# A change to a kernel

A Trainium2 kernel in raw Bass. Each change is traced through the code before it is run; then its result is given, and at the end why.

## The inputs

From the reference program:

~~~python
kernel_name = 'mk_prb_d1_jaxref_r8_db2e30'
~~~

The reference program's inputs, by name, type and shape:

~~~text
L0_attn_x: float32 [32, 256, 128]
L0_attn_ln1_g: float32 [128]
L0_attn_ln1_b: float32 [128]
L0_attn_ln2_g: float32 [128]
L0_attn_ln2_b: float32 [128]
L0_attn_rms_in_w: float32 [128]
L0_attn_Wq: float32 [128, 128]
L0_attn_Wk: float32 [128, 128]
L0_attn_Wv: float32 [128, 256]
L0_attn_conv_q_w: float32 [128, 4]
L0_attn_conv_k_w: float32 [128, 4]
L0_attn_conv_v_w: float32 [256, 4]
L0_attn_Wa: float32 [128, 4]
L0_attn_dt_bias: float32 [4]
L0_attn_A_log: float32 [4]
L0_attn_Wb: float32 [128, 4]
L0_attn_Wg: float32 [128, 256]
L0_attn_o_norm_w: float32 [64]
L0_attn_Wo: float32 [256, 128]
L0_attn_W2: float32 [128, 128]
L0_attn_b2: float32 [128]
L0_ffn_shared_up: float32 [2, 64, 128]
L0_ffn_shared_down: float32 [2, 128, 64]
L0_ffn_routed_up: float32 [16, 64, 128]
L0_ffn_routed_down: float32 [16, 128, 64]
L0_ffn_router_w: float32 [16, 128]
~~~

## The kernel

This version passes the check below. Parts that the changes do not touch are left out, as marked.

~~~python
from contextlib import ExitStack
import concourse.bass as bass
from concourse import mybir
F32 = mybir.dt.float32
BF16 = mybir.dt.bfloat16
ALU = mybir.AluOpType
ACT = mybir.ActivationFunctionType
AX = mybir.AxisListType
P = 128
T = 256
SEQ = 4
N = SEQ * T
TILES = N // P
HALF = 512
C = 32
NC_SEQ = T // C
NCH = N // C
H = 4
KD = 32
VD = 64
# ... lines 21 to 43 left out
def step_at(r, i, groups):
    s = NSTEPS * r + i - BEHIND
    return divmod(s, NSTEPS) if 0 <= s < groups * NSTEPS else None
def _jobs(groups):
# ... lines 48 to 50 left out
    def steps(r, places):
        mixed.extend(("up", *step_at(r, i, groups)) for i in places if step_at(r, i, groups))
# ... lines 53 to 58 left out
    for r in range(groups + 1):
# ... lines 60 to 68 left out
        if r == groups:
# ... lines 70 to 77 left out
        dense += [("pairs", r, q) for q in range(4)]
        dense += [("qkv", r, b, hf) for b in (2, 3) for hf in range(2)]
        if r + 1 < groups:
            features(r + 1)
        dense += [("mergeX", r)]
        if r + 1 < groups:
# ... lines 84 to 89 left out
def build(nc, x, consts, sel_in, wproj_in, wup_in, wdown_in, wo_in, w2_in, router_in, vecs_in, rowb_in,
          out, scr_a, scr_t):
    groups = x.shape[0] // N
    ctx = ExitStack()
    with ctx:
        def sb(name, shape, dt=F32):
            return ctx.enter_context(nc.sbuf_tensor(name, shape, dt))
        class Signal:
            def __init__(self, name, per, first=0):
                self.sem = ctx.enter_context(nc.semaphore(name))
                self.per, self.first = per, first
            def at(self, g, k):
                return g * self.per + (self.first + k)
# ... lines 103 to 135 left out
        fromst = sb("fromst", [P, NCH, C])
# ... lines 137 to 172 left out
        vtok = sb("vtok", [P, NCH, VD])
        egend = sb("egend", [P, NCH])
        state = sb("state", [P, SEQ, VD])
# ... lines 176 to 193 left out
        at, at_turned = am, brow[:, :, :]
# ... lines 195 to 214 left out
        dense, mixed = _jobs(groups)
# ... lines 216 to 233 left out
        rstd1_ready = Signal("rstd1_ready", 1)
        xn_ready = Signal("xn_ready", 1)
        xs_ready = Signal("xs_ready", 1)
        xx2_ready = Signal("residual_sum_ready", 1)
        xres_loaded = Signal("x_again_loaded", 16)
        hsq_ready = Signal("hsq_ready", 2)
        rms_ready = Signal("rms_ready", 1)
        hn_ready = Signal("hn_ready", 1)
        er_ready = Signal("router_exp_ready", 1)
        gate_ready = Signal("gate_ready", 1)
        gate_stored = Signal("gate_stored", 16)
        gate_loaded = [Signal(f"gates{n}_loaded", 32 * len(ROUTED) // DEPTH) for n in range(DEPTH)]
        hid_ready = Signal("hidden_gated", len(ROUTED))
        zexp_ready = Signal("zexp_ready", 2)
        gb_ready = Signal("decay_beta_ready", 1)
        conv_ready = Signal("conv_ready", 4)
        act_ready = Signal("act_ready", 4)
        sq_ready = Signal("qk_squares_ready", 2)
        rl2_ready = Signal("qk_scale_ready", 2)
        kq_ready = Signal("kq_ready", 2)
        mcum_ready = Signal("mcum_ready", 1)
        mask_ready = Signal("masked_decay_ready", 2)
        at_ready = Signal("at_ready", 4)
        at_stored = Signal("at_stored", 16)
        lane_ready = Signal("lanes_loaded", 64)
        inv_ready = Signal("inverse_ready", 1)
        inv_stored = Signal("inverse_stored", 16)
        tt_loaded = Signal("tt_loaded", 64)
        ttb_ready = Signal("ttb_ready", 1)
        at_turned_ready = Signal("at_turned_ready", 1)
        inv_turned_ready = Signal("inverse_turned_ready", 1)
        scaled_ready = Signal("scaled_kq_ready", 3)
        kcol_ready = Signal("kcol_ready", 1)
        pt_ready = Signal("pt_ready", 1)
        down_done = Signal("down_done", 2 * BLKS)
        y_evac = Signal("ffn_added", 2, 1)
        s_ready = Signal("state_ready", 1 + NC_SEQ)
        ks_full = Signal("ks_full", NC_SEQ)
        r_ready = Signal("resid_ready", NC_SEQ)
        d_full = Signal("delta_full", NC_SEQ)
        d_ready = Signal("delta_ready", NC_SEQ)
        o_full = Signal("o_full", NC_SEQ)
        o_ready = Signal("o_ready", NC_SEQ)
        ds_full = Signal("state_sum_full", NC_SEQ)
        osq_ready = Signal("o_squares_ready", NC_SEQ)
        oms_ready = Signal("o_mean_ready", NC_SEQ)
        orr_ready = Signal("o_scale_ready", NC_SEQ)
        oT_ready = Signal("oT_ready", NC_SEQ)
        og_ready = Signal("og_ready", NC_SEQ)
        stats2 = Signal("stats2_ready", 1)
        rstd2_ready = Signal("rstd2_ready", 1)
        h2_ready = Signal("h2_ready", 1)
        def bank(g, name, *rest):
            return ps[:, bank_at[(name, g, *rest)][0], :]
        def room(g, name, *rest):
            job = (name, g, *rest)
            b, n = bank_at[job]
            assert ahead[b].pop(0) == job, job
            return free[b].sem, n + 1
        def filled(g, name, *rest):
            return full[bank_at[(name, g, *rest)][0]].sem
        def full_of(g, name, *rest):
            b, n = bank_at[(name, g, *rest)]
            return full[b].sem, n + 1
        def emptied(g, name, *rest):
            return free[bank_at[(name, g, *rest)][0]].sem
        def copied(g, name, *rest):
            b, n = bank_at[(name, g, *rest)]
# ... lines 302 to 317 left out
        def step(r, i):
            return step_at(r, i, groups)
        def hid_at(p, n):
            return (p * NSTEPS + n) % DEPTH
        last_p = groups - 1
        block = ctx.enter_context(nc.Block())
        @block.sync
        def _(sp):
# ... lines 326 to 362 left out
                    .then_inc(xres_loaded.sem, 16)
            def store_gate(g):
                sp.wait_ge(*copied(g, "gateT"))
                sp.dma_start(gate_scr[g % 2].rearrange("e t n -> (e t) n"), gateT[:]).then_inc(gate_stored.sem, 16)
            def load_gate(q, at_):
                hf, m = STEPS[ROUTED[at_]]
                if at_ == 0:
                    sp.wait_ge(gate_stored.sem, gate_stored.at(q, 16))
                before = q * len(ROUTED) + at_ - DEPTH
                if before >= 0:
                    sp.wait_ge(hid_ready.sem, before + 1)
                for e in range(2):
                    row = gate_scr[q % 2][2 * (m - 1) + e, 4 * hf:4 * hf + 4, :].rearrange("t n -> (t n)")
                    sp.dma_start(gates[e * (P // 2):(e + 1) * (P // 2), at_ % DEPTH, :],
                                 row.unsqueeze(0).broadcast_to([P // 2, HALF])) \
                        .then_inc(gate_loaded[at_ % DEPTH].sem, 16)
            def load_behind(r, i):
                if step(r, i) and step(r, i)[1] in ROUTED:
                    q, n = step(r, i)
                    q, at_ = divmod(q * len(ROUTED) + gated(n) - 1 + DEPTH, len(ROUTED))
                    if q < groups:
                        load_gate(q, at_)
            def round_(r):
                p, g = r - 1, r
                for i in range(NSTEPS):
                    if i == 1 and g + 1 < groups:
                        load_next(g)
                    if i == 3 and g < groups:
                        load_again(g)
                    if i == 4 and g < groups:
                        store_gate(g)
# ... lines 394 to 400 stand in the diff
                    if i == 13 and g < groups:
                        relayout_back(g)
                    load_behind(r, i)
            for r in range(groups + 1):
                round_(r)
            store(last_p)
            sp.wait_ge(y_stored.sem, 16 * groups + 1)
        @block.gpsimd
        def _(pool):
            def rsqrt_into(dst, src, tmp, eps, link):
                link(pool.tensor_tensor(tmp, src, k_(eps).broadcast_to(list(src.shape)), ALU.add))
                return pool.tensor_tensor(dst, tmp, k_(K_MHALF).broadcast_to(list(src.shape)), ALU.pow)
            def front(g, link):
                pool.wait_ge(stats1.sem, stats1.at(g, 1))
                pool.tensor_tensor(less[:, 0, :], mv[:, :, 0], k_(K_MONE).broadcast_to([P, TILES]), ALU.mult)
                link(rsqrt_into(rstd[:, :], mv[:, :, 1], lnw[:, 0, :], K_LNEPS, link))
                link(pool.tensor_tensor(lnw[:, 1, :], mv[:, :, 1], rstd[:, :], ALU.mult))
                link(pool.tensor_tensor(less[:, 1, :], less[:, 0, :], rstd[:, :], ALU.mult))
                link(pool.tensor_tensor(lnw[:, 2, :], lnw[:, 1, :], rstd[:, :], ALU.mult))
                rsqrt_into(rs2[:, :], lnw[:, 2, :], lnw[:, 3, :], K_LNEPS, link).then_inc(rstd1_ready.sem, 1)
            def masks(g):
                pool.wait_ge(conv_ready.sem, conv_ready.at(g, 2))
                pool.wait_ge(*copied(g, "decay", 1))
                pool.tensor_tensor(pmask, decay[:], bc_mid(cst[:, C_UPTO:C_UPTO + C], NCH), ALU.mult) \
                    .then_inc(mask_ready.sem, 1)
                pool.wait_ge(*copied(g, "brow", 1))
                pool.tensor_tensor(am, decay[:], brow[:], ALU.mult).then_inc(mask_ready.sem, 1)
            def out_norm(p, c, link):
                pool.wait_ge(oms_ready.sem, oms_ready.at(p, c + 1))
                rsqrt_into(orr[:, c::NC_SEQ], oms[:, c::NC_SEQ], omr[:, c::NC_SEQ], K_EPS, link) \
                    .then_inc(orr_ready.sem, 1)
            def out_gate(p, c):
                pool.wait_ge(oT_ready.sem, oT_ready.at(p, c + 1))
                for v2 in range(2):
                    ins = pool.tensor_tensor(bchunk(og, v2, c), bchunk(og, v2, c), bchunk(ogate, v2, c), ALU.mult)
# ... lines 436 to 447 left out
            def sums(p):
                if p + 2 < groups:
# ... lines 450 to 462 left out
            def round_(r):
                p, g, after = (q if 0 <= q < groups else None for q in (r - 1, r, r + 1))
                chain = [0]
                def link_b(ins):
# ... lines 467 to 469 left out
                for c in range(NC_SEQ):
                    if p is not None and c >= 1:
                        out_norm(p, c - 1, link_b)
# ... lines 473 to 481 left out
                if p is not None:
                    out_norm(p, NC_SEQ - 1, link_b)
# ... lines 484 to 490 left out
            for r in range(groups + 1):
                round_(r)
        @block.scalar
        def _(act):
# ... lines 495 to 543 left out
            def rms(g):
                act.preload_act_table_set("natural_log_exp_and_others")
# ... lines 546 to 549 left out
                    act.activation(half(rl[:, 0, :], hf), bank(g, "rms", hf), ACT.Ln, bias=k_(K_EPS)) \
                        .then_inc(emptied(g, "rms", hf), 1)
                act.wait_ge(*copied(g, "rms", 0))
                act.wait_ge(*copied(g, "rms", 1))
                act.activation(rl[:, 0, :], rl[:, 0, :], ACT.Exp, scale=-0.5).then_inc(rms_ready.sem, 1)
            def small_exps(g, link):
                act.preload_act_table_set("natural_log_exp_and_others")
                act.wait_ge(*copied(g, "router"))
                act.activation(er[:], lsh[:], ACT.Exp).then_inc(er_ready.sem, 1)
                act.wait_ge(*copied(g, "ab"))
                link(act.activation(zabs[:], zab[:], ACT.Abs))
                act.activation(zexp[:], zabs[:], ACT.Exp, scale=-1.0).then_inc(zexp_ready.sem, 1)
                act.wait_ge(zexp_ready.sem, zexp_ready.at(g, 1))
                act.activation(zln[:], zexp[:, :, 0:H], ACT.Ln, bias=k_(K_ONE)).then_inc(zexp_ready.sem, 1)
            def silu(g, b4):
                act.wait_ge(conv_ready.sem, conv_ready.at(g, b4 + 1))
                act.activation(conv[:, b4, :], conv[:, b4, :], ACT.Silu).then_inc(act_ready.sem, 1)
            def squares(g, b2):
                act.wait_ge(act_ready.sem, act_ready.at(g, b2 + 1))
                act.activation(sq[:, b2, :], conv[:, b2, :], ACT.Square).then_inc(sq_ready.sem, 1)
            def early(p, g, c):
                if c == 0 and g is not None:
                    project(g, 0)
                    if not g:
                        project(g, 1)
                if c == 1 and g:
                    project(g, 1)
                if c == 2:
                    if g is not None:
                        for hf in range(2):
                            act.wait_ge(*full_of(g, "brow", hf))
# ... lines 581 to 587 stand in the diff
                    take_gate(g)
                if c >= 6 and g is not None:
                    project(g, c - 4)
            def late(p, g, after, c, link):
                if c == 0:
                    if g is not None:
                        small_exps(g, link)
                    if p:
                        norm2(p - 1)
                if c in (1, 2) and g is not None:
                    silu(g, c - 1)
                    squares(g, c - 1)
                if c == 3 and g is not None:
                    exp_of(g, "fromstart", fromst)
                if c == 5 and after is not None:
                    normalise(after)
                if c == 6 and after is not None:
                    normalise_again(after)
            def take_gate(g):
                act.wait_ge(*full_of(g, "gateT"))
                if g:
                    act.wait_ge(gate_stored.sem, gate_stored.at(g - 1, 16))
                act.activation(gateT[:], bank(g, "gateT")[:, 0:P], ACT.Copy).then_inc(emptied(g, "gateT"), 1)
            def norms(g, b2):
                for hf in range(2):
                    act.wait_ge(*full_of(g, "l2", b2, hf))
                    act.activation(half(rl[:, b2, :], hf), bank(g, "l2", b2, hf), ACT.Ln,
                                   bias=k_(K_EPSQ if b2 == 0 else K_EPS)).then_inc(emptied(g, "l2", b2, hf), 1)
                act.wait_ge(*copied(g, "l2", b2, 0))
                act.wait_ge(*copied(g, "l2", b2, 1))
                act.activation(rl[:, b2, :], rl[:, b2, :], ACT.Exp, scale=-0.5).then_inc(rl2_ready.sem, 1)
            def keep_pt(p, g):
                act.wait_ge(*copied(g, "pairs", 3))
# ... lines 621 to 627 left out
            def gelu(r, i):
                if step(r, i):
                    p, n = step(r, i)
                    act.wait_ge(*full_of(p, "up", n))
# ... lines 632 to 634 left out
                    act.activation(hid[:, hid_at(p, n), :], bank(p, "up", n), ACT.Gelu).then_inc(emptied(p, "up", n), 1)
# ... lines 636 to 646 left out
            def o_copy(p, c):
                act.wait_ge(o_full.sem, o_full.at(p, c + 1))
                act.activation(bseq(o, c), by_seq(BANK_O), ACT.Copy).then_inc(o_ready.sem, 1)
            def o_squares(p, c):
                act.wait_ge(o_ready.sem, o_ready.at(p, c + 1))
                act.activation(bseq(on, c), bseq(o, c), ACT.Square, scale=VD ** -0.5).then_inc(osq_ready.sem, 1)
            def norm2(p):
                act.wait_ge(rstd2_ready.sem, rstd2_ready.at(p, 1))
                for t in range(TILES):
                    ins = act.activation(h2[:, t, :], x2[:, t, :], ACT.Identity, scale=rstd2[:, t:t + 1],
                                         bias=less2[:, 1, t:t + 1])
                ins.then_inc(h2_ready.sem, 1)
            def turned(p):
                act.wait_ge(xx2_ready.sem, xx2_ready.at(p, 1))
                act.wait_ge(*full_of(p, "h2T", 0))
                act.wait_ge(*full_of(p, "h2T", 1))
                for hf in range(2):
                    act.activation(half(h2T, hf), bank(p, "h2T", hf), ACT.Identity,
                                   scale=vecs[:, V_LN2G:V_LN2G + 1], bias=vecs[:, V_LN2B:V_LN2B + 1]) \
                        .then_inc(emptied(p, "h2T", hf), 1)
            def gelu2(p):
                for hf in range(2):
                    act.wait_ge(*full_of(p, "w2", hf))
                    act.activation(half(gelT, hf), bank(p, "w2", hf), ACT.Gelu, bias=vecs[:, V_B2:V_B2 + 1]) \
                        .then_inc(emptied(p, "w2", hf), 1)
            def round_(r):
                p, g, after = (q if 0 <= q < groups else None for q in (r - 1, r, r + 1))
                chain = [0]
                def link(ins):
                    chain[0] += 1
# ... lines 677 to 682 stand in the diff
                        gelu(r, 2 * c - 1)
                    if c != 3:
                        gelu(r, 2 * c)
                    early(p, g, c)
                    if p is not None:
                        o_copy(p, c)
                        o_squares(p, c)
                    if p and c == 1:
                        turned(p - 1)
                    if p and c == 2:
                        gelu2(p - 1)
                    if c == 2:
                        gelu(r, 5)
                    late(p, g, after, c, link)
                    if c == 3:
                        gelu(r, 6)
                gelu(r, 15)
                if after is not None:
                    features(after)
                gelu(r, 16)
                if after is not None:
                    feature_squares(after)
                gelu(r, 17)
                if g is not None:
                    merge(g)
                if after is not None:
                    rms(after)
                if g is not None:
                    silu(g, 2)
                    silu(g, 3)
# ... lines 713 to 724 left out
            for r in range(groups + 1):
                round_(r)
        @block.vector
        def _(dve):
# ... lines 729 to 733 left out
            def convolve(g, b4, link):
# ... lines 735 to 737 left out
                for i in range(PAD):
                    w = vecs[:, V_CONV + TAPS * b4 + i:V_CONV + TAPS * b4 + i + 1]
                    ins = dve.scalar_tensor_tensor(out=cv, in0=raw[b4][:, :, i:i + T], scalar=w, in1=cv,
# ... lines 741 to 784 left out
            def take_inverse(g, link):
                dve.wait_ge(*full_of(g, "mergeZ"))
                z = bank(g, "mergeZ").rearrange("p (c i) -> p c i", i=HB)
                ins = dve.tensor_tensor(ttb0[:, :, HB:C], ttb0[:, :, HB:C], z, ALU.subtract)
# ... lines 789 to 791 left out
            def early(p, g, after, c, link):
# ... lines 793 to 820 left out
                if c == 4:
                    pairs(g, (0, 1))
# ... lines 823 to 828 left out
            def late(p, g, c, link):
# ... lines 830 to 839 left out
                if c == 4:
                    pairs(g, (2, 3))
# ... lines 842 to 864 left out
            def scale(p, g):
# ... lines 866 to 870 left out
                dve.tensor_tensor(kg[:], chunks(conv[:, 1, :]), fromst[:], ALU.mult).then_inc(scaled_ready.sem, 1)
                dve.tensor_tensor(kend[:], kcol, bc_last(decay[:, :, C - 1], C), ALU.mult) \
                    .then_inc(scaled_ready.sem, 1)
                dve.tensor_tensor(qg[:], chunks(conv[:, 0, :]), fromst[:], ALU.mult).then_inc(scaled_ready.sem, 1)
            def scale_one(g, b2):
                dve.wait_ge(rl2_ready.sem, rl2_ready.at(g, b2 + 1))
                dve.tensor_tensor(conv[:, b2, :], conv[:, b2, :], rl[:, b2, :], ALU.mult) \
                    .then_inc(kq_ready.sem, 1)
            def keys_in_columns(g):
                dve.wait_ge(kq_ready.sem, kq_ready.at(g, 2))
                dve.transpose(kcol, chunks(conv[:, 1, :])).then_inc(kcol_ready.sem, 1)
            def pairs(g, quarters):
                dve.wait_ge(mask_ready.sem, mask_ready.at(g, 2))
                for q in quarters:
                    dve.wait_ge(*full_of(g, "pairs", q))
                    pr = bank(g, "pairs", q).rearrange("p (c n) -> p c n", n=2 * C)
                    eight = slice(8 * q, 8 * q + 8)
                    dve.tensor_tensor(at[:, eight, :], pr[:, :, C:2 * C], am[:, eight, :], ALU.mult) \
                        .then_inc(at_ready.sem, 1)
                    dve.tensor_tensor(pmask[:, eight, :], pr[:, :, 0:C], pmask[:, eight, :],
                                      ALU.mult).then_inc(emptied(g, "pairs", q), 1)
            def clear_lanes(p, link):
                if p:
                    dve.wait_ge(*full_of(p - 1, "w2", 1))
                link(dve.memset(lane_t, 0.0))
                link(dve.memset(raw_[:, LANE_T:LANE_T + N:C + 1], 1.0))
            def turn_pairs(g):
                dve.wait_ge(*copied(g, "brow", 1))
                dve.wait_ge(mask_ready.sem, mask_ready.at(g, 2))
                dve.transpose(bcol, brow[:]).then_inc(bcol_ready.sem, 1)
                dve.wait_ge(bcol_ready.sem, bcol_ready.at(g, 1))
                dve.wait_ge(at_ready.sem, at_ready.at(g, 4))
                dve.transpose(at_turned, at).then_inc(at_turned_ready.sem, 1)
            def to_columns(g):
                for v2 in range(2):
                    dve.wait_ge(act_ready.sem, act_ready.at(g, 3 + v2))
                    dve.transpose(vtok[:, :, v2 * 32:v2 * 32 + 32], chunks(conv[:, 2 + v2, :]))
                dve.wait_ge(*copied(g, "fromstart", 1))
                dve.tensor_copy(egend[:], fromst[:, :, C - 1])
            def product(r, i):
                if step(r, i) and step(r, i)[1] in ROUTED:
                    p, n = step(r, i)
                    at_ = gated(n) - 1
                    arrived = gate_loaded[at_ % DEPTH]
                    dve.wait_ge(arrived.sem, arrived.at(p, 32 * (at_ // DEPTH + 1)))
                    dve.wait_ge(*copied(p, "up", n))
                    h = hid[:, hid_at(p, n), :]
                    dve.tensor_tensor(h, h, gates[:, at_ % DEPTH, :], ALU.mult).then_inc(hid_ready.sem, 1)
            def add_ffn(p, hf):
                four = slice(4 * hf, 4 * hf + 4)
                dve.wait_ge(xres_loaded.sem, xres_loaded.at(p, 16))
                dve.wait_ge(down_done.sem, down_done.at(p, (hf + 1) * BLKS))
                xres = xres_[p % 3]
                dve.tensor_tensor(xres[:, four, :], tiles(ps[:, BANK_Y, :]), xres[:, four, :], ALU.add) \
                    .then_inc(y_evac.sem, 1)
            def chunk_first(p, c, link):
                dve.wait_ge(ks_full.sem, ks_full.at(p, c + 1))
                dve.tensor_tensor(resid[:], bseq(vtok, c), by_seq(*KS), ALU.subtract).then_inc(r_ready.sem, 1)
                dve.wait_ge(s_ready.sem, s_ready.at(p, c + 1))
                link(dve.tensor_tensor(sdec[:], state[:], bc_last(egend[:, c::NC_SEQ], VD), ALU.mult))
            def chunk_last(p, c):
                dve.wait_ge(ds_full.sem, ds_full.at(p, c + 1))
                dve.tensor_tensor(state[:], sdec[:], by_seq(*D), ALU.add).then_inc(s_ready.sem, 1)
            def out_mean(p, c):
                dve.wait_ge(osq_ready.sem, osq_ready.at(p, c + 1))
                dve.tensor_reduce(oms[:, c::NC_SEQ], bseq(on, c), AX.X, ALU.add).then_inc(oms_ready.sem, 1)
            def out_turn(p, c, link):
                dve.wait_ge(orr_ready.sem, orr_ready.at(p, c + 1))
                link(dve.tensor_tensor(bseq(on, c), bseq(o, c), bc_last(orr[:, c::NC_SEQ], VD), ALU.mult))
                for v2 in range(2):
                    ins = dve.transpose(bchunk(og, v2, c), bseq(on, c)[:, :, v2 * 32:v2 * 32 + 32])
                ins.then_inc(oT_ready.sem, 1)
            def residual(p):
                for hf in range(2):
                    four = slice(4 * hf, 4 * hf + 4)
                    dve.wait_ge(*full_of(p, "enc", hf))
                    dve.tensor_tensor(x2[:, four, :], tiles(bank(p, "enc", hf)), xn_[p % 3][:, four, :], ALU.add) \
                        .then_inc(emptied(p, "enc", hf), 1)
            def statistics2(p):
                for hf in range(2):
                    dve.wait_ge(*copied(p, "enc", hf))
                for t in range(TILES):
                    ins = dve.bn_stats(st2[:, t, :], x2[:, t, :])
                ins.then_inc(dve_p.sem, 1)
                dve.wait_ge(dve_p.sem, dve_p.at(p, 1))
                dve.memset(spare[:, 0:1], 0.0)
                for t in range(TILES):
                    last = dve.bn_aggr(mv2[:, t, :], st2[:, t, :])
                last.then_inc(stats2.sem, 1)
            def output(p):
                dve.wait_ge(xx2_ready.sem, xx2_ready.at(p, 1))
                for hf in range(2):
                    four = slice(4 * hf, 4 * hf + 4)
                    dve.wait_ge(*full_of(p, "final", hf))
                    xres = xres_[p % 3]
                    dve.tensor_tensor(xres[:, four, :], tiles(bank(p, "final", hf)), xres[:, four, :], ALU.add) \
                        .then_inc(emptied(p, "final", hf), 1)
            def inverse_step(j, link):
                left = HB - 1 - j
                m = lane_m[:, 0:2 * (j + 1) * left].rearrange("p (b l i) -> p b l i", b=2, i=left)
                row = diag_a[:, :, j:j + 1, j + 1:HB].broadcast_to([P, 2, j + 1, left])
                col = diag_t[:, :, 0:j + 1, j:j + 1].broadcast_to([P, 2, j + 1, left])
                link(dve.tensor_tensor(m, row, col, ALU.mult))
                return dve.tensor_tensor(diag_t[:, :, 0:j + 1, j + 1:HB], diag_t[:, :, 0:j + 1, j + 1:HB], m,
                                         ALU.subtract)
            def round_(r):
                p, g, after = (q if 0 <= q < groups else None for q in (r - 1, r, r + 1))
                chain = {"a": 0, "b": 0}
                def link_a(ins):
                    chain["a"] += 1
                    ins.then_inc(dve_a.sem, 1)
                    dve.wait_ge(dve_a.sem, dve_a.at(g, chain["a"]))
                def link_b(ins):
# ... lines 984 to 1006 stand in the diff
                        chunk_last(p, c)
                    if c != 3:
# ... lines 1009 to 1014 stand in the diff
                    out_turn(p, NC_SEQ - 2, link_b)
                    out_mean(p, NC_SEQ - 1)
                product(r, 15)
                if g is not None:
                    turn_inverse(g)
                    convolve(g, 3, link_a)
                if p is not None:
                    out_turn(p, NC_SEQ - 1, link_b)
# ... lines 1023 to 1033 stand in the diff
                    assert chain["b"] == dve_b.per, chain
                if after is not None:
                    new_hn(after)
                if g is None:
                    statistics2(p)
                    output(p)
            def weights():
                dve.wait_ge(loaded.sem, 144)
                dve.tensor_scalar(wproj[:], wproj_raw, vecs[:, V_RMS:V_RMS + 1], None, ALU.mult)
                dve.tensor_scalar(wo[:, 0, :], wo_raw[:, 0, :], vecs[:, V_ON0:V_ON0 + 1], None, ALU.mult)
                dve.tensor_scalar(wo[:, 1, :], wo_raw[:, 1, :], vecs[:, V_ON1:V_ON1 + 1], None, ALU.mult)
                dve.tensor_copy(ident_b[:], ident).then_inc(cst_ready.sem, 1)
                dve.wait_ge(cst_ready.sem, 3)
                dve.tensor_scalar(neg_a[:], exp_a[:], -1.0, None, ALU.mult).then_inc(cst_ready.sem, 1)
                dve.wait_ge(cst_ready.sem, 4)
            statistics(0)
            weights()
            new_hn(0)
            for r in range(groups + 1):
                round_(r)
        @block.tensor
        def _(pe):
            pe.wait_ge(loaded.sem, 144)
            pe.wait_ge(cst_ready.sem, 4)
            def one(g, job, lhs, rhs):
                pe.wait_ge(*room(g, *job))
                pe.matmul(bank(g, *job), lhs, rhs, start=True, stop=True).then_inc(filled(g, *job), 1)
            def turn(g, job, blocks):
                pe.wait_ge(*room(g, *job))
                for n, t in enumerate(blocks):
                    ins = pe.transpose(bank(g, *job)[:, n * P:(n + 1) * P], t, ident)
# ... lines 1065 to 1086 left out
            def slot(g, c):
                if c == 0:
                    pe.wait_ge(hn_ready.sem, hn_ready.at(g, 1))
                    project(g, 0)
                    if not g:
                        project(g, 1)
                    pe.wait_ge(*copied(g, "xnT", 0))
                    pe.wait_ge(*copied(g, "xnT", 1))
                    pe.wait_ge(*room(g, "router"))
                    for t in range(TILES):
                        ins = pe.matmul(bank(g, "router")[:, t * E:(t + 1) * E], xnT_[g % 2][:, t * P:(t + 1) * P], wrout[:],
                                        start=True, stop=True)
                    ins.then_inc(filled(g, "router"), 1)
                    pe.wait_ge(*room(g, "ab"))
                    for t in range(TILES):
                        ins = pe.matmul(bank(g, "ab")[:, t * 2 * H:(t + 1) * 2 * H], hn[:, t * P:(t + 1) * P],
                                        wproj[:, W_AB:W_AB + 2 * H], start=True, stop=True)
                    ins.then_inc(filled(g, "ab"), 1)
                if c == 1 and g:
                    project(g, 1)
                if c == 2:
                    pe.wait_ge(gb_ready.sem, gb_ready.at(g, 1))
                    for name, kind in (("grow", 0), ("brow", 1)):
                        for hf in range(2):
                            turn(g, (name, hf), [gb[:, kind, t].rearrange("p h r -> p (h r)")
                                                 for t in range(4 * hf, 4 * hf + 4)])
                if c == 3:
                    pe.wait_ge(mcum_ready.sem, mcum_ready.at(g, 1))
                    sums_of(g, "decay", C_LATER)
                    for b2 in range(2):
                        pe.wait_ge(sq_ready.sem, sq_ready.at(g, b2 + 1))
                        col = (C_HEADQ, C_HEAD)[b2]
                        for hf in range(2):
# ... lines 1120 to 1126 stand in the diff
                mc = mcum.rearrange("p c i -> p (c i)")
                for hf in range(2):
                    one(g, (name, hf), cst[:, col:col + P], half(mc, hf))
            def pairs(g, quarters):
                pe.wait_ge(kq_ready.sem, kq_ready.at(g, 2))
                for q in quarters:
                    pe.wait_ge(*room(g, "pairs", q))
                    hold()
                    for n in range(8):
                        cols = slice((8 * q + n) * C, (8 * q + n + 1) * C)
                        ins = heads(n, bank_at[("pairs", g, q)][0], 2 * C, lambda r: conv[r, 1, cols],
                                    lambda r: conv[r, 0:2, cols], True, True)
                    ins.then_inc(filled(g, "pairs", q), 1)
            def merge(g, part):
                if part == 0:
                    pe.wait_ge(at_turned_ready.sem, at_turned_ready.at(g, 1))
                    pe.wait_ge(inv_turned_ready.sem, inv_turned_ready.at(g, 1))
                    pe.wait_ge(*room(g, "mergeX"))
                    hold()
                for c in range(part * NCH // 4, (part + 1) * NCH // 4):
                    ins = heads(c, bank_at[("mergeX", g)][0], HB, lambda r: at_turned[r, c, :],
                                lambda r: ttb0[r, c, HB:C], True, True)
                if part == 3:
                    ins.then_inc(filled(g, "mergeX"), 1)
            def merge_last(g, part):
                if part == 0:
                    pe.wait_ge(*copied(g, "mergeX"))
                    pe.wait_ge(*room(g, "mergeZ"))
                    hold()
                for c in range(part * NCH // 4, (part + 1) * NCH // 4):
                    ins = heads(c, bank_at[("mergeZ", g)][0], HB,
# ... lines 1158 to 1166 left out
            def up(r, i):
                if step(r, i):
                    p, n = step(r, i)
                    hf, m = STEPS[n]
                    one(p, ("up", n), wup[:, m, :], half(xnT_[p % 2], hf))
            def down(r, i):
                if step(r, i):
                    p, n = step(r, i)
                    hf, m = STEPS[n]
                    if m == 0:
                        pe.wait_ge(*copied(p, "up", n))
# ... lines 1178 to 1187 left out
            def chunk_first(p, c):
                if c == 0:
                    if p:
                        pe.wait_ge(s_ready.sem, s_ready.at(p, 0))
                        pe.wait_ge(o_ready.sem, o_ready.at(p, 0))
                    pe.wait_ge(scaled_ready.sem, scaled_ready.at(p, 3))
                pe.wait_ge(s_ready.sem, s_ready.at(p, c + 1))
                if c == 0:
                    hold()
                for b in range(SEQ):
                    ins = heads(b, BANK_CHAIN, VD, lambda r: kg[r, b * NC_SEQ + c, :],
                                lambda r: state[r, b, :], True, True)
                ins.then_inc(ks_full.sem, 1)
                if c:
                    pe.wait_ge(o_ready.sem, o_ready.at(p, c))
                for b in range(SEQ):
                    heads(b, BANK_O, VD, lambda r: qg[r, b * NC_SEQ + c, :], lambda r: state[r, b, :],
                          b == 0, False)
# ... lines 1206 to 1221 left out
                                lambda r: delta[r, b, :], True, True, at_=1)
                ins.then_inc(ds_full.sem, 1)
                for b in range(SEQ):
                    ins = heads(b, BANK_O, VD, lambda r: pt[r, b * NC_SEQ + c, :],
                                lambda r: delta[r, b, :], False, True)
                ins.then_inc(o_full.sem, 1)
            def project_out(p, hf):
                pe.wait_ge(og_ready.sem, og_ready.at(p, NC_SEQ))
                pe.wait_ge(*room(p, "enc", hf))
                for n in range(4):
                    t = 4 * hf + n
                    for v2 in range(2):
                        ins = pe.matmul(bank(p, "enc", hf)[:, n * P:(n + 1) * P], og[:, v2, t * P:(t + 1) * P],
                                        wo[:, v2, :], start=(v2 == 0), stop=(v2 == 1))
                ins.then_inc(filled(p, "enc", hf), 1)
            def turn_h2(p):
                pe.wait_ge(h2_ready.sem, h2_ready.at(p, 1))
                for hf in range(2):
                    turn(p, ("h2T", hf), [h2[:, t, :] for t in range(4 * hf, 4 * hf + 4)])
            def project_w2(p):
                for hf in range(2):
                    pe.wait_ge(*copied(p, "h2T", hf))
                    one(p, ("w2", hf), w2[:], half(h2T, hf))
            def turn_out(p):
                for hf in range(2):
                    pe.wait_ge(*copied(p, "w2", hf))
                    turn(p, ("final", hf), [gelT[:, t * P:(t + 1) * P] for t in range(4 * hf, 4 * hf + 4)])
            def round_(r):
                p, g, after = (q if 0 <= q < groups else None for q in (r - 1, r, r + 1))
                for c in range(NC_SEQ):
# ... lines 1252 to 1267 stand in the diff
                        project_w2(p - 1)
                    if p and c == 5:
# ... lines 1270 to 1282 stand in the diff
                    features(after)
                if g is None:
                    up(r, 16)
                    up(r, 17)
                    down(r, 14)
                    down(r, 15)
                    project_out(p, 0)
                    project_out(p, 1)
                else:
                    up(r, 16)
                    merge(g, 0)
                    up(r, 17)
                    merge(g, 1)
                    down(r, 14)
                    merge(g, 2)
                    down(r, 15)
                    merge(g, 3)
                    if after is not None:
                        rms(after)
                    merge_last(g, 0)
                    out_gates(g, 0, 0)
                    merge_last(g, 1)
                    out_gates(g, 0, 1)
                    merge_last(g, 2)
                    if p is not None:
                        project_out(p, 0)
                    merge_last(g, 3)
                    if p is not None:
                        project_out(p, 1)
                    out_gates(g, 1, 0)
                    out_gates(g, 1, 1)
# ... lines 1314 to 1319 left out
            for r in range(groups + 1):
# ... lines 1321 to 1384 left out
~~~

## The check

Each version is built for the chip and then run in the instruction-level simulator with its race detector on. The run must end, and the outputs must be finite and agree with the reference within bounds. A version can fail by a data race, a semaphore race, a deadlock, NaN or inf, wrong values, a read of memory that it has not written, or a refusal by the build. The simulator fills memory that was never written with NaN and refuses most reads of bytes that still belong to an earlier tile.

## Change 1, to the kernel above

~~~diff
--- before.py
+++ after.py
@@ -394,7 +394,7 @@
                         if g == 0:
                             for at_ in range(DEPTH):
                                 load_gate(0, at_)
-                    if i == 8 and g < groups:
+                    if i == 9 and g < groups:
                         relayout(g)
                     if i == 11 and p >= 1:
                         store(p - 1)
@@ -581,7 +581,6 @@
                             act.activation(brow[:, 16 * hf:16 * hf + 16, :], chunks(bank(g, "brow", hf)), ACT.Copy) \
                                 .then_inc(emptied(g, "brow", hf), 1)
                 if c == 3 and g is not None:
-                    act.preload_act_table_set("natural_log_exp_and_others")
                     exp_of(g, "decay", decay)
                     norms(g, 0)
                     norms(g, 1)
@@ -677,6 +676,8 @@
                     ins.then_inc(act_a.sem, 1)
                     act.wait_ge(act_a.sem, act_a.at(g, chain[0]))
                 for c in range(NC_SEQ):
+                    if g is not None and c == 3:
+                        act.preload_act_table_set("natural_log_exp_and_others")
                     if p is not None:
                         delta_copy(p, c)
                     if c and c != 3:
@@ -984,23 +985,21 @@
                     chain["b"] += 1
                     ins.then_inc(dve_b.sem, 1)
                     dve.wait_ge(dve_b.sem, dve_b.at(p, chain["b"]))
+                if p is not None:
+                    chunk_first(p, 0, link_b)
                 for c in range(NC_SEQ):
-                    if p is not None:
-                        chunk_first(p, c, link_b)
+                    if c == 4:
+                        product(r, 6)
+                    if c:
+                        product(r, 2 * c - 1)
                     if p and c == 0:
                         statistics2(p - 1)
                     if p is not None and c:
                         out_mean(p, c - 1)
-                    if p is not None and c == 5:
-                        add_ffn(p, 1)
                     if g is not None:
                         early(p, g, after, c, link_a)
                     if p is not None and c == 1:
                         add_ffn(p, 0)
-                    if c == 4:
-                        product(r, 6)
-                    if c:
-                        product(r, 2 * c - 1)
                     if p is not None:
                         if c >= 2:
                             out_turn(p, c - 2, link_b)
@@ -1009,6 +1008,10 @@
                         product(r, 2 * c)
                     if p and c == 5:
                         output(p - 1)
+                    if p is not None and c + 1 < NC_SEQ:
+                        chunk_first(p, c + 1, link_b)
+                    if p is not None and c == 4:
+                        add_ffn(p, 1)
                     if g is not None:
                         late(p, g, c, link_a)
                 if p is not None:
@@ -1023,11 +1026,11 @@
                 product(r, 16)
                 if g is not None:
                     scale(p, g)
+                    dve.memset(state[:], 0.0).then_inc(s_ready.sem, 1)
                 product(r, 17)
                 if g is not None:
                     take_inverse(g, link_a)
                     to_columns(g)
-                    dve.memset(state[:], 0.0).then_inc(s_ready.sem, 1)
                     assert chain["a"] == dve_a.per, chain
                 if p is not None:
                     residual(p)
@@ -1120,7 +1123,7 @@
                             one(g, ("l2", b2, hf), cst[:, col:col + P], half(sq[:, b2, :], hf))
                     turn_gate(g)
                 if c == 4:
-                    pairs(g, (0, 1))
+                    pairs(g, (0,))
                 if c >= 6:
                     project(g, c - 4)
             def sums_of(g, name, col):
@@ -1252,16 +1255,18 @@
                     if p is not None:
                         chunk_first(p, c)
                     up(r, 2 * c)
+                    if g is not None and c == 5:
+                        pairs(g, (3,))
                     if p is not None:
                         chunk_middle(p, c)
                     if g is not None:
                         slot(g, c)
-                    if c >= 6:
+                    if c >= 4:
                         down(r, 2 * c - 2)
+                    if g is not None and c == 4:
+                        pairs(g, (1,))
                     if p is not None:
                         chunk_last(p, c)
-                    if g is not None and c == 4:
-                        pairs(g, (2,))
                     if p and c == 1:
                         turn_h2(p - 1)
                     if p and c == 2:
@@ -1270,13 +1275,13 @@
                         turn_out(p - 1)
                     if c == 1:
                         down(r, -1)
-                    if c < 6:
+                    if c < 4:
                         down(r, 2 * c - 2)
                     if g is not None and c == 3:
                         sums_of(g, "fromstart", C_HEAD)
+                    up(r, 2 * c + 1)
                     if g is not None and c == 4:
-                        pairs(g, (3,))
-                    up(r, 2 * c + 1)
+                        pairs(g, (2,))
                     if c:
                         down(r, 2 * c - 1)
                 if after is not None:
~~~

### Trace

1. Hunks in order.
- SP: `relayout(g)` moves from i == 8 to i == 9.
- ACT: the preload of `natural_log_exp_and_others` moves from `early` at c == 3 to the top of trip 3, ahead of `delta_copy`.
- DVE loop: `chunk_first(p, 0)` is issued before the loop and `chunk_first(p, c + 1)` before `late(c)`. Products 6 and 2c-1 move up. `add_ffn(p, 1)` moves from early trip 5 to trip 4. Touched: `resid`, `sdec`, `ks_full`, `r_ready`, `dve_b`, `y_evac`.
- DVE tail: `memset(state)` with its increment of `s_ready` moves from after `to_columns` to before `product(r, 17)`.
- PE: pairs 0 stays in slot 4. Pairs 1 and 2 come later in trip 4, and pairs 3 comes in trip 5. `down(r, 2c-2)` moves ahead of `chunk_last` for c = 4 and 5.

2. SP. `load_behind(r, 8)` now precedes `relayout`. If it issues a load, its wait is on `hid_ready`, an increment of some product. Products up to 8 are issued on DVE by trip 4 before `late`, where the last `at_ready` increment comes (`pairs(g, (2, 3))`). The load therefore does not need the relayout. The body of `relayout` is left out, but its place among its consumers is still before i == 13.

3. ACT. Could another function displace the set between the new preload and `exp_of(g, "decay")`? At c == 3, `if c != 3: gelu(r, 2 * c)` and `if c and c != 3` skip both Gelus. Only `delta_copy` stands between; its body is left out, and its name suggests a copy. Copy is in every set by the Trainium skill's page on ScalarE. A wrong set is unlikely here.

4. DVE loop, trip 4. The order is now: chunk_first(4) (issued in trip 3), products 6 and 7, out_mean(3), early with pairs 0 and 1, out_turn(2), chunk_last(4), product 8, chunk_first(5), add_ffn(p, 1), late with pairs 2 and 3. The place of `chunk_last` among `out_turn` and product 8 is as the diff context shows.
PE trip 4: chunk_first, up 8, chunk_middle, pairs 0, down 6, pairs 1, chunk_last, up 9, pairs 2, down 7. Trip 5: chunk_first, up 10, pairs 3, chunk_middle.
Can the two block each other? DVE's pairs 1 needs PE only up to pairs 1. Down 6 needs product 6, already issued. DVE's chunk_last(4) needs PE's `ds_full` in trip 4. DVE's chunk_first(5) needs `ks_full` in trip 5, which stands after PE's pairs 2 and down 7. Down 7 needs product 7, already issued.

5. Does down 7 wait for `add_ffn(p, 1)`, which stands behind chunk_first(5)? The wait on `y_evac` is left out. In the old order add_ffn(p, 1) also stood behind DVE chunk_first(5), and down 7 also stood in PE trip 4. The dependence is therefore no tighter than before. Down 8 now precedes PE chunk_last(5), but add_ffn(p, 1) needs only `ks_full` from the head of PE trip 5. No cycle appears.

6. `resid` reuse: chunk_first(5) rewrites `resid` after chunk_last(4), whose `ds_full` wait follows PE's reads of step 4. `sdec` is read by chunk_last(4) before chunk_first(5) rewrites it, behind its wait on `s_ready`, which chunk_last(4) raises. The read of the new `state` is covered by `dve.wait_ge(s_ready.sem, s_ready.at(p, c + 1))`. These hold.

7. PE pairs: the order 0, 1, 2, 3 still matches `dense += [("pairs", r, q) for q in range(4)]`. DVE's `late` at c == 4 needs pairs 3, reached after PE chunk_first(5) and up 10. DVE's chunk_first(5) no longer holds anything PE needs there. The bank of up 10 is emptied by ACT, whose omitted waits cannot be checked.

8. The memset. Is `state` still being read? The last readers outside DVE are PE's KS and O matmuls of c = 7. They precede the `ds_full` increment that `chunk_last(p, 7)` awaited. Values: `s_ready` has per 9; chunk_last brings it to 9p+9, and the memset of g gives 9g+1. The count sequence is unchanged and the overwrite is safe.

9. What else did the increment to 9g+1 cover? The old order was `to_columns(g)`, then `memset(state).then_inc(s_ready)`. `to_columns` writes `vtok` by `dve.transpose(vtok[...])` and `egend` by `dve.tensor_copy(egend[:], ...)`, neither with a `then_inc`. The readers are in the next round's `chunk_first`: `dve.tensor_tensor(resid[:], bseq(vtok, c), ...)` and `bc_last(egend[:, c::NC_SEQ], VD)`. Both are on DVE. The Trainium skill's VectorE page states that DVE program order does not make a same-engine read-after-write safe and that a semaphore is wanted. The kernel follows this with `link` and `dve_p`.
Old chain for group 0: to_columns, memset completes, s_ready = 1, PE passes `s_ready.at(0, 1)`, ks_full = 1, DVE passes `ks_full.at(0, 1)` and reads `vtok`. The later wait on `s_ready.at(0, 1)` covered `egend` likewise.

10. New chain: scale, memset (s_ready = 1), product 17, take_inverse, to_columns. The value 1 is reached before `to_columns` issues, so both waits say nothing about it. Does PE wait on anything later from DVE before `ks_full`? Its printed waits in chunk_first(p, 0) are `s_ready.at(p, 0)`, `o_ready.at(p, 0)`, `scaled_ready.at(p, 3)` and `s_ready.at(p, 1)`, all from before `to_columns`. `hn_ready` is awaited only in `slot`, after `ks_full`. `hold` and lines 1314 to 1319 are left out.

11. Could another DVE wait cover it? Take g = groups-1: `after` is None, so `new_hn` is not called. After to_columns come at most `residual(p)`, which waits for enc banks filled by PE, and then `chunk_first(g, 0)`. PE's `project_out` waits on `og_ready` and on room in its banks; mergeZ is read in `take_inverse`, ahead of to_columns. The increments in `residual` are awaited only in `statistics2`, now and before issued after chunk_first(·, 0). No printed wait observes an increment made after the `vtok` and `egend` writes. Intervening instructions may hide the stale read on a chip, but they do not create a semaphore order.

12. Weighing. No deadlock shows in the moved chunk and pair steps, and the set preload and state overwrite are sound. The fault met first is the unordered DVE write and read of `vtok`, then of `egend`, at the head of the next round. The race detector should report it before any value is compared. The remaining doubt is a wait in the omitted lines that happens to cover it. The forecast is a data race.

Verdict before the run: it fails with a data race (chance of passing: 24 in 100).

### Result

The version failed with a data race.

~~~text
RaceCondition: Single-core race (core 0)
READ(vtok) without proper synchronization with prior op WRITE(vtok) which is DVE instruction #165, but this READ is only synchronized with DVE instructions through #163.
Prior Instruction I-3624 : DVE StreamTranspose wait:S[act_ready]>=3 out=[dt.float32@vtok_set:[[2048, 128], [64, 32], [1, 32]]] in=[dt.float32@conv_set+2048:[[4096, 128], [1, 1024]]] 
Current Instruction I-3634 : DVE TensorTensor wait:S[ks_full]>=1 out=[dt.float32@resid_set:[[256, 128], [1, 256]]] in=[dt.float32@vtok_set:[[2048, 128], [512, 4], [1, 64]], dt.float32@ps_set+3072:[[4096, 128], [1, 256]]] op=AluOpType.subtract  update:S[resid_ready]++1
~~~

## Trying a fix

Steps 9 and 10 found this fault. The READ is `resid`'s subtraction, I-3634, behind `ks_full` >= 1; the WRITE is `to_columns`' transpose, I-3624, DVE #165, while the order reaches only #163. The memset's increment must again follow both `vtok` writes and the `egend` copy.

~~~diff
--- before.py
+++ after.py
@@ -908,5 +908,5 @@
                     dve.transpose(vtok[:, :, v2 * 32:v2 * 32 + 32], chunks(conv[:, 2 + v2, :]))
                 dve.wait_ge(*copied(g, "fromstart", 1))
-                dve.tensor_copy(egend[:], fromst[:, :, C - 1])
+                dve.tensor_copy(egend[:], fromst[:, :, C - 1]).then_inc(s_ready.sem, 1)
             def product(r, i):
                 if step(r, i) and step(r, i)[1] in ROUTED:
@@ -1027,5 +1027,5 @@
                 if g is not None:
                     scale(p, g)
-                    dve.memset(state[:], 0.0).then_inc(s_ready.sem, 1)
+                    dve.memset(state[:], 0.0)
                 product(r, 17)
                 if g is not None:
~~~

The memset stays early, and one increment per group now rides on the `egend` copy, so `s_ready` keeps its nine per group. It follows the memset and both transposes on DVE; PE passes it before `ks_full`, and DVE's own `s_ready` wait covers `egend`. The risk is a deadlock so far hidden: `add_ffn(p, 1)` in trip 4 may need a down step behind pairs 3, whose bank assignment is left out. A pass is more likely than not. Chance of passing: 80 in 100.

The patched version passed the check.

The run confirms that moving the increment alone closes the race in the simulator; the patched version was not run on a chip. The patch cures the fault and keeps the early memset, but gives up its early signal: PE again waits for `to_columns` before it reads `state`. "must again follow" is too strong, since a separate signal awaited before both reads would also do. The feared deadlock, a guess at left-out banks, did not appear.

## Why change 1 failed

The deciding rule is on the Trainium skill's VectorE page: order on the DVE queue does not make a same-engine read-after-write safe; here nothing that DVE had waited for covered the `vtok` write. Before the change, an increment made for `state` protected `vtok` and `egend` only because its place came after their writes.

Harm on a chip is unclear: the page measured stale reads between consecutive operations and found them gone with one intervening DVE operation. That is a measurement, and here other DVE operations stand between the `vtok` writes and the read.

The trace in hindsight. Steps 9 and 10 decided it.

Step 5 is false in "add_ffn(p, 1) needs only `ks_full`": `add_ffn` also waits for `xres_loaded.at(p, 16)` and for `down_done.at(p, 2 * BLKS)` at hf = 1.

Step 11 is false in "awaited only in `statistics2`": `emptied` and `room` both return `free[b].sem`, so PE waits in `room` can observe those increments too. The message shows that none covered this read.

Steps 2, 3, 5, 7 and 10 leaned on left-out lines. The failing run settles the doubt about a covering wait there for `vtok`. The pass of the patched version shows, for the simulator, that the reordered chunks, pairs, preload and relayout neither deadlock nor race together; none was tested alone.

To carry over. When an instruction that carries a semaphore increment is moved earlier on its queue, list the reads and writes it used to follow and now precedes. Check that each later access that conflicts with one of them is still ordered after it, and that a later read of a moved-past write, on the Vector engine itself too, still has a wait that covers the write.
